# A change to a kernel

A Trainium2 kernel in raw Bass. Each change is traced through the code before it is run; then its result is given, and at the end why.

## The inputs

The reference program's inputs, by name, type and shape:

~~~text
x: float32 [64, 128, 256]
ctx_1024: float32 [64, 128, 256]
L0_xattn_igate_w: float32 [4, 768]
L0_xattn_igate_b: float32 [4]
L0_xattn_fgate_w: float32 [4, 768]
L0_xattn_fgate_b: float32 [4]
L0_xattn_out_w: float32 [256]
L0_ffn_weight: float32 [256, 256]
L1_xattn_Wq: float32 [256, 256]
L1_xattn_Wkv: float32 [256, 512]
L1_ffn_w_gate: float32 [1024, 256]
L1_ffn_w_up: float32 [1024, 256]
L1_ffn_w_down: float32 [256, 1024]
~~~

## The kernel

This version passes the check below. Parts that the changes do not touch are left out, as marked.

~~~python
from contextlib import ExitStack
import concourse.bass as bass
from concourse import mybir
P = 128
B = 64
E = 256
NH = 4
DH = E // NH
EC = E // P
GB = 4
NG = B // GB
INNER = 1024
IC = INNER // P
HEAD_ROOT = 8.0
AUG = DH + 1
VG = E + 2 * NH + NH
BANKS = 8
LN_EPS = 1e-5
NORM_EPS = 1e-8
Q_EPS = 1e-5
ROUND = 12582912.0
OFFSET = 1536.0
DEPTH = 3
CODE = 8388608.0 + 0x6600
ALU = mybir.AluOpType
ACT = mybir.ActivationFunctionType
AX = mybir.AxisListType
F32 = mybir.dt.float32
F16 = mybir.dt.float16
BF16 = mybir.dt.bfloat16
STAGES = ("TB", "TC", "DX", "MB", "QK", "T1", "F0", "UA", "TX", "UB", "VG", "T2", "SC", "TA", "GA", "WT", "O",
          "WG", "WU", "WD")
NEW = {"TC", "TX", "VG", "GA", "TA"}
MID = {"TB", "DX", "MB", "QK", "UA", "UB"}
OLD = {"T1", "F0", "T2", "SC", "WT", "O"}
WEIGHTS = {"W0", "WG", "WU", "WD"}
USES = {"KQ": 2, "GT": 1, "TB": 1, "TC": 2, "TX": 2, "UA": 2, "UB": 2, "TA": 1, "GA": 1, "GQ": 1, "MB": 1, "WS": 1, "W0": 1, "WG": 2, "WU": 2,
        "WD": 2}
def uses(stages):
    return [(s, i) for s in stages for i in range(USES.get(s, GB))]
def stages(*groups):
    return [s for s in STAGES if any(s in g for g in groups)]
FIRST = uses(("TC", "TX", "KQ", "GQ", "VG", "GT", "GA", "TA"))
SECOND = uses(("TB", "TC", "DX", "MB", "QK", "WS", "UA", "TX", "UB", "W0", "VG", "TA", "GA"))
BODY = uses(stages(NEW, MID, OLD))
WEIGHTS_AT = {0: "WG", 1: "WU", 2: "WD"}
def body(z):
    return uses(stages(NEW, MID, OLD, {WEIGHTS_AT[z]} if z in WEIGHTS_AT else ()))
def half(b):
    return ("UA" if b < GB // 2 else "UB"), b % (GB // 2)
class Banks:
    def __init__(self, order, start):
        count = [sum(1 for i in range(start) if i % BANKS == k) for k in range(BANKS)]
        self.at = {}
        self.stages = list(dict.fromkeys(stage for stage, _ in order))
        for i, use in enumerate(order):
            k = (start + i) % BANKS
            count[k] += 1
            self.at[use] = (k, count[k])
    def __call__(self, stage, i=0):
        return self.at[(stage, i)]
class Places:
    def __init__(self, places, count):
        self.at = {}
        self.stages = tuple(places)
        for stage, banks in places.items():
            for i, k in enumerate(banks):
                count[k] += 1
                self.at[(stage, i)] = (k, count[k])
    def __call__(self, stage, i=0):
        return self.at[(stage, i)]
    def part(self, *stages):
        some = Places({}, None)
        some.at, some.stages = self.at, stages
        return some
def last_places():
    start = len(FIRST) + len(SECOND) + sum(len(body(z)) for z in range(NG - 2))
    count = [sum(1 for i in range(start) if i % BANKS == k) for k in range(BANKS)]
    one, two = (4, 5, 6, 7), (0, 1, 2, 3)
    a = Places({"TB": (6,), "DX": (7, 0, 1, 2), "MB": (3,), "QK": (4, 5, 6, 7), "T1": two, "UA": (4, 5), "UB": (6, 7),
                "F0": two, "T2": one, "SC": one, "WT": one, "O": one}, count)
    b = Places({"T1": two, "F0": two, "T2": two, "SC": two, "WT": two, "O": two}, count)
    return a, b
assert (len(FIRST) + len(SECOND) + sum(len(body(z)) for z in range(NG - 2))) % BANKS == 6
def build(nc, x, ctx_in, ig_w, ig_b, fg_w, fg_b, out_w, w0, wq, wkv, w_gate, w_up, w_down, out):
    rows_q = nc.dram_tensor("rows_q", [B, P, E], BF16, kind="Internal").ap()
    with ExitStack() as ctx:
        def sb(name, shape, dt=F32):
            return ctx.enter_context(nc.sbuf_tensor(name, shape, dt))
        def sem(name):
            return ctx.enter_context(nc.semaphore(name))
        banks = ctx.enter_context(nc.psum_tensor("bank", [P, BANKS, 512], F32))
        ps = [banks[:, k, :] for k in range(BANKS)]
        ident = sb("ident", [P, P])
        ident_h = sb("ident_h", [P, P], F16)
        upto = sb("upto", [P, P])
        before = sb("before", [P, P])
        ones = sb("ones", [P, P])
        minus_half = sb("minus_half", [P, 16])
# ... lines 100 to 109 left out
        WX = sb("WX", [P, EC, VG])
        WGQ = sb("WGQ", [P, EC, 32])
# ... lines 112 to 114 left out
        GT = sb("GT", [P, EC, E])
        W0T = sb("W0T", [P, EC, E])
        WGU = sb("WGU", [P, EC, 2, INNER], BF16)
        WD = sb("WD", [P, IC, E], F16)
        head_scale = sb("head_scale", [P, E])
        mean_abs = sb("mean_abs", [P, 4])
        mean_inv = sb("mean_inv", [P, 4])
        part_abs = sb("part_abs", [P, 4])
        w0_mean = sb("w0_mean", [P, EC])
        gt_mean = sb("gt_mean", [P, EC])
        raw = sb("raw", [P, 8, E])
        wtmp = sb("wtmp", [P, 8, E])
        grow = sb("grow", [2 * NH, 3 * E])
        gsum = sb("gsum", [2 * NH, E])
        brow = sb("brow", [1, 2 * NH])
        brow_at = sb("brow_at", [1, GB, 32])
        orow = sb("orow", [1, E])
        xg = sb("xg", [P, 2, GB, E])
        cg = sb("cg", [P, 2, GB, E])
        qn = sb("qn", [P, GB, E])
        qcT = [sb(f"qcT{p}", [P, 2 * EC, GB, P]) for p in range(2)]
        keyT = [sb(f"keyT{p}", [P, EC, GB * P]) for p in range(2)]
        vg = [sb(f"vg{r}", [P, GB, VG]) for r in range(3)]
        vaug = [sb(f"vaug{p}", [P, GB, NH, AUG]) for p in range(2)]
        spl = [sb(f"spl{p}", [P, P], BF16) for p in range(2)]
        thr = [sb(f"thr{p}", [P, GB * NH]) for p in range(2)]
        gates = sb("gates", [P, GB, 2 * NH])
        gneg = sb("gneg", [P, GB, NH])
        gabs = sb("gabs", [P, GB, NH])
        gexp = sb("gexp", [P, GB, NH])
        glog = sb("glog", [P, GB, NH])
        nlf = sb("nlf", [P, GB, 32])
        igr = sb("igr", [P, GB, 32])
        am = sb("am", [P, P])
        am_run = sb("am_run", [P, P])
        ncs = sb("ncs", [P, P])
        r1 = sb("r1", [P, P])
# ... lines 152 to 154 left out
        D = sb("D", [P, GB, NH, P])
        C = sb("C", [P, GB, NH, P])
# ... lines 157 to 180 left out
        rs = [sb(f"rs{i}", [P, GB]) for i in range(4)]
        def flat(t):
            names = " ".join("abc"[:len(t.shape) - 1])
            return t[tuple(slice(None) for _ in t.shape)].rearrange(f"p {names} -> p ({names})")
        def rows(t, n, dt=F32):
            return flat(t).bitcast(dt).rearrange("p (r n) -> p r n", n=n) if dt != F32 else \
                flat(t).rearrange("p (r n) -> p r n", n=n)
        w_qk, w_qkT = x1T, hh
        w_raw = [x2T[:, 0:2, :], raw[:, :, :], nrm[:, :, :], wtmp[:, :, :]]
        full = [sem(f"full{k}") for k in range(BANKS)]
        clear = [sem(f"clear{k}") for k in range(BANKS)]
        wload = [sem(f"wload{i}") for i in range(8)]
        consts = sem("consts")
# ... lines 194 to 203 left out
        x_in = [sem(f"x_in{p}") for p in range(2)]
        c_in = [sem(f"c_in{p}") for p in range(2)]
        x_out = sem("x_out")
        stats = [sem(f"stats{i}") for i in range(4)]
# ... lines 208 to 211 left out
        shift_ready = [sem(f"shift_ready{i}") for i in range(4)]
        mean_rstd = [sem(f"mean_rstd{i}") for i in range(4)]
        d_exp = sem("d_exp")
        d_cut = sem("d_cut")
        u_copied = sem("u_copied")
        hstep = sem("hstep")
        h_var = sem("h_var")
        h_rstd = sem("h_rstd")
        h_out = sem("h_out")
        h_scaled = sem("h_scaled")
        hchain = sem("hchain")
        x1_ready = sem("x1_ready")
        x2_ready = sem("x2_ready")
        x3_ready = sem("x3_ready")
        vaug_ready = sem("vaug_ready")
        gstep = sem("gstep")
        g_exp = sem("g_exp")
        g_log = sem("g_log")
        g_ready = sem("g_ready")
        am_copied = sem("am_copied")
        am_ready = sem("am_ready")
        sstep = sem("sstep")
        spl_ready = sem("spl_ready")
        m_ready = sem("m_ready")
        thr_ready = sem("thr_ready")
        row_maxed = sem("row_maxed")
        maxed = sem("maxed")
        exped = sem("exped")
        inved = sem("inved")
        FB = 4
        fx = [xg[:, 0, :, :], xg[:, 1, :, :], cg[:, 0, :, :], cg[:, 1, :, :]]
        fn = raw[:, 0:GB, :]
        fr = raw[:, GB:2 * GB, :]
        famax = sb("famax", [P, FB])
        fscale = sb("fscale", [P, FB])
        fs127 = sb("fs127", [P, FB])
        back = sb("back", [P, B, 2])
        fback = sb("fback", [P, 2, FB, 2])
        fq = sb("fq", [P, GB, E], BF16)
        fqT = sb("fqT", [P, FB, EC, P], BF16)
        fsil = flat(D).rearrange("p (i n) -> p i n", i=2)
        fh = [flat(vg[k])[:, 0:INNER + 1] for k in (1, 2)]
        fhr = flat(wtmp).rearrange("p (i n) -> p i n", i=2)
        fhr_low = fhr.bitcast(F16).rearrange("p i (n w) -> p i n w", w=2)[:, :, :, 0]
        fhT = sb("fhT", [P, 2, INNER], F16)
        w_tern = [rows(fqT, E, F16)[:, 0:2, :]]
        w_low = {n: w_raw[n].bitcast(F16).rearrange("p r (n w) -> p r n w", w=2)[:, :, :, 0] for n in (1, 2, 3)}
        hmax = sb("hmax", [P, FB])
        hinv = sb("hinv", [P, FB])
        hscale = sb("hscale", [P, FB])
        hback = sb("hback", [P, FB])
        fy = nrm[:, 0:2, :]
        fo = [x1, x2]
        f_in = [sem(f"f_in{p}") for p in range(4)]
        f_out = [sem(f"f_out{p}") for p in range(2)]
        f_n = sem("f_n")
        f_am = sem("f_am")
        f_sc = sem("f_sc")
        f_r = sem("f_r")
        f_q = sem("f_q")
        x_turned = [sem(f"x_turned{s}") for s in range(FB)]
        q_out = sem("q_out")
        f_back = sem("f_back")
        f_hm = sem("f_hm")
        f_guard = sem("f_guard")
        f_hinv = sem("f_hinv")
        f_hs = sem("f_hs")
        f_hback = sem("f_hback")
        f_hr = sem("f_hr")
        f_y = sem("f_y")
        f_done = sem("f_done")
        fsc1 = sem("fsc1")
        g_full, g_clear = sem("g_full"), sem("g_clear")
        u_full, u_clear = sem("u_full"), sem("u_clear")
        h_full, h_clear = sem("h_full"), sem("h_clear")
        o_full, o_clear = sem("o_full"), sem("o_clear")
        held = {"dve": sem("held_dve"), "pool": sem("held_pool"), "sp": sem("held_sp")}
        def hold(name, eng, semaphore, value):
            eng.wait_ge(semaphore, value)
            eng.sem_inc(held[name], 1)
        bG, bU, bank_o = 4, 6, [ps[2], ps[3]]
        gate, up = (banks[:, k:k + 2, :].rearrange("p k n -> p (k n)") for k in (bG, bU))
        bank_h = [ps[k].bitcast(F16) for k in (0, 1)]
        x2_last, x3_last = hh, qn
        block = ctx.enter_context(nc.Block())
        def grp(t, g):
            return t[bass.ds(g * GB, GB), :, :].rearrange("b s e -> s b e")
        def schedule(eng, turn):
            turn(Banks(FIRST, 0), 0, None, None, None, None, 0, 0)
            turn(Banks(SECOND, len(FIRST)), 1, 0, None, None, None, 1, 1)
            at = len(FIRST) + len(SECOND)
            for z in range(NG - 2):
                y, w = (z - k if z >= k else None for k in (1, 2))
                turn(Banks(body(z), at), z + 2, z + 1, z, y, w, z % 2, (z + 2) % 3)
                at += len(body(z))
        fore, aft = last_places()
        @block.sync
        def _(sp):
# ... lines 310 to 314 left out
            sp.dma_start(orow[:, :], out_w.rearrange("(o n) -> o n", o=1)).then_inc(wload[0], 16)
            sp.dma_start(cg[:, 0, :, :], grp(ctx_in, 0)).then_inc(c_in[0], 16)
            sp.dma_start(WX[:, :, 0:E], wkv[:, E:].rearrange("(c p) n -> p c n", p=P)).then_inc(wload[6], 16)
            sp.dma_start(w_qk[:, 0:2, :], wq.rearrange("(c p) n -> p c n", p=P)).then_inc(wload[1], 16)
            sp.dma_start(w_qk[:, 2:4, :], wkv[:, 0:E].rearrange("(c p) n -> p c n", p=P)).then_inc(wload[1], 16)
            sp.dma_start(w_raw[0], w0.rearrange("(c p) n -> p c n", p=P)).then_inc(wload[2], 16)
            sp.dma_start(w_raw[1], w_gate.rearrange("(c p) n -> p c n", p=P)).then_inc(wload[3], 16)
            sp.dma_start(w_raw[2], w_up.rearrange("(c p) n -> p c n", p=P)).then_inc(wload[4], 16)
            sp.dma_start(w_raw[3], w_down.rearrange("(c p) n -> p c n", p=P)).then_inc(wload[5], 16)
            def store(g):
                sp.wait_ge(x3_ready, GB * g + GB)
                sp.dma_start(grp(out, g), x3[:, :, :]).then_inc(x_out, 16)
            def load(g, p):
                sp.wait_ge(vaug_ready, GB * (g - 1))
                sp.dma_start(cg[:, p, :, :], grp(ctx_in, g)).then_inc(c_in[p], 16)
            def load_x(g, p):
                sp.wait_ge(x1_ready, g - 1)
                sp.dma_start(xg[:, p, :, :], grp(x, g)).then_inc(x_in[p], 16)
            sp.dma_start(xg[:, 1, :, :], grp(x, 1)).then_inc(x_in[1], 16)
            sp.dma_start(cg[:, 1, :, :], grp(ctx_in, 1)).then_inc(c_in[1], 16)
            load(2, 0)
            load_x(2, 0)
            with sp.Fori(0, NG // 2 - 2) as j:
                for p in range(2):
                    z = 2 * j + p
                    load(z + 3, 1 - p)
                    load_x(z + 3, 1 - p)
                    store(z)
            load(NG - 1, 1)
            load_x(NG - 1, 1)
            store(NG - 4)
            store(NG - 3)
            sp.wait_ge(q_out, 16 * (NG - 3) + 16)
            def rows_turned(b, s):
                sp.dma_start_transpose(fqT[:, s, :, :], rows_q[b, :, :]).then_inc(x_turned[s], 16)
            for b in range(FB):
                rows_turned(b, b)
            sp.wait_ge(x1_ready, NG)
            sp.wait_ge(vaug_ready, GB * NG)
            sp.wait_ge(x_out, 16 * (NG - 2))
            for g in range(4):
                sp.dma_start(fx[g], grp(out, g)).then_inc(f_in[g], 16)
            store(NG - 2)
            sp.wait_ge(x3_ready, GB * NG)
            sp.dma_start(grp(out, NG - 1), x3_last[:, :, :]).then_inc(x_out, 16)
            def group_out(g):
                sp.wait_ge(f_done, FB * g + FB)
                sp.dma_start(grp(out, g), fo[g % 2][:, :, :]).then_inc(f_out[g % 2], 16)
                if g + 4 < NG:
                    sp.dma_start(fx[g % 4], grp(out, g + 4)).then_inc(f_in[g % 4], 16)
            def ffn_block(i):
                if i + FB < B:
                    hold("sp", sp, u_full, i + 1)
                    rows_turned(i + FB, i % FB)
                if i % FB == FB - 1 and i >= FB:
                    group_out(i // FB - 1)
            for i in range(B):
                for g, at in ((NG - 3, 18), (NG - 2, 36), (NG - 1, 54)):
                    if i == at:
                        sp.wait_ge(f_q, g + 1)
                        sp.dma_start(grp(rows_q, g), fq[:, :, :]).then_inc(q_out, 16)
                if i == FB * (NG - 6):
                    sp.wait_ge(x_out, 16 * NG)
                for g in range(NG - 3, NG):
                    if i == FB * (g - 1):
                        sp.wait_ge(q_out, 16 * (g + 1) + 16)
                ffn_block(i)
            group_out(NG - 1)
            for p in range(2):
                sp.wait_ge(f_out[p], 8 * NG + 16)
        @block.tensor
        def _(pe):
            pe.wait_ge(consts, 1)
            pe.wait_ge(wprep, 1)
            for c in range(EC):
                pe.transpose(ps[6][:, 8 * c:8 * c + 8], grow[:, c * P:(c + 1) * P], ident[0:8, 0:8])
                mm = pe.transpose(ps[6][:, 16 + 8 * c:24 + 8 * c], gsum[:, c * P:(c + 1) * P], ident[0:8, 0:8])
            mm.then_inc(wpe, 1)
            pe.matmul(ps[7][:, 0:1], brow_at[:, :, :].rearrange("o b g -> o (b g)"), ones[0:1, 0:1], start=True, stop=True)
            pe.matmul(ps[7][:, 128:128 + E], ones[0:1, :], orow[:, :], start=True, stop=True).then_inc(wpe, 1)
            def turn(bank, n, m, z, y, w, p, r):
                q = 1 - p
                def open_(stage, i=0):
                    k, value = bank(stage, i)
                    pe.wait_ge(clear[k], value)
                    return ps[k]
                def shut(mm, stage, i=0):
                    mm.then_inc(full[bank(stage, i)[0]], 1)
                def moved(stage, i=0):
                    k, value = bank(stage, i)
                    pe.wait_ge(clear[k], value + 1)
                def gate_rows(o):
                    for i in range(GB // 2):
                        moved("TX", i)
                    for c in range(EC):
                        for b in range(GB):
                            mm = pe.matmul(o[32 * b:32 * b + 32, 3 * P:4 * P], WGQ[:, c, :], qcT[p][:, c, b, :],
                                           start=(c == 0), stop=(c == EC - 1), skip_group_check=True)
                    return mm
                for stage in bank.stages:
                    if stage == "QK":
                        for pair in range(GB // 2):
                            o = [open_("QK", 2 * pair + odd) for odd in range(2)]
                            for i in range(GB):
                                b, c = 2 * pair + i // 2, i % 2
                                mm = [pe.matmul(o[odd][:, i * P:(i + 1) * P],
                                                qcT[q][odd * DH:(odd + 1) * DH, EC + c, b, :],
                                                qcT[q][odd * DH:(odd + 1) * DH, c, b, :],
                                                start=True, stop=True) for odd in range(2)]
                            for odd in range(2):
                                shut(mm[odd], "QK", 2 * pair + odd)
                    if stage == "WS":
                        o = open_("WS")
# ... lines 428 to 458 left out
                    if stage == "TC":
                        pe.wait_ge(c_in[p], 8 * (n - p) + 16)
                        for i in range(GB // 2):
                            o = open_("TC", i)
# ... lines 463 to 467 left out
                    if stage == "TX":
                        for i in range(GB // 2):
                            o = open_("TX", i)
                            pe.wait_ge(qn_ready, GB * n + 2 * i + 2)
                            for c in range(EC):
                                for k in range(2):
                                    mm = pe.transpose(o[:, (2 * c + k) * P:(2 * c + k + 1) * P],
                                                      qn[:, 2 * i + k, c * P:(c + 1) * P], ident[:, :])
                            shut(mm, "TX", i)
                    if stage in ("TA", "TB"):
                        rows_at, turned = (0, qcT[p]) if stage == "TA" else (1, qcT[q])
                        o = open_(stage)
                        if isinstance(n, int) and n == 0:
                            moved("GT")
                        for c in range(EC):
                            mm = pe.matmul(o[:, :], GT[:, c, rows_at * P:(rows_at + 1) * P],
# ... lines 484 to 495 left out
                    if stage == "GT":
                        o = open_("GT")
                        moved("KQ", 0)
                        moved("KQ", 1)
                        for f in range(EC):
                            for c in range(EC):
                                mm = pe.matmul(o[:, f * E:(f + 1) * E], w_qkT[:, 2 + c, f * P:(f + 1) * P],
                                               w_qkT[:, c, :], start=(c == 0), stop=(c == EC - 1))
                        shut(mm, "GT")
                    if stage == "GQ":
                        pe.wait_ge(wcopy, 2)
                        shut(gate_rows(open_("GQ")), "GQ")
                    if stage == "VG":
                        if isinstance(n, int) and n == 0:
                            pe.wait_ge(wload[6], 16)
                        for b in range(GB):
                            o = open_("VG", b)
                            moved("TC", b // 2)
                            for c in range(EC):
                                mm = pe.matmul(o[:, 0:VG], qcT[p][:, EC + c, b, :], WX[:, c, :],
                                               start=(c == 0), stop=(c == EC - 1))
                            if b == GB - 1:
                                moved(*(("GQ", 0) if "GQ" in bank.stages else half(b)))
                                mm = pe.transpose(o[:, 3 * P:4 * P], gate_turned[:, :], ident[:, :])
                            shut(mm, "VG", b)
                    if stage == "GA":
                        o = open_("GA")
                        pe.wait_ge(g_ready, 2 * n + 2)
                        lf = nlf[:, :, :].rearrange("p b r -> p (b r)")
                        ig = igr[:, :, :].rearrange("p b r -> p (b r)")
                        pe.matmul(o[:, 0:P], lf, before[:, :], start=True, stop=False)
                        pe.matmul(o[:, 0:P], ig, ident[:, :], start=False, stop=True)
                        shut(pe.matmul(o[:, P:2 * P], lf, upto[:, :], start=True, stop=True), "GA")
                    if stage == "MB":
                        o = open_("MB")
                        pe.wait_ge(m_ready, m + 1)
                        picked = ident[:, :].rearrange("p (b j) -> p b j", j=32)[:, :, NH:2 * NH]
                        shut(pe.matmul(o[:, 0:16], mT[:, :], picked, start=True, stop=True), "MB")
                    if stage in ("UA", "UB"):
                        for b in range(GB):
                            if half(b)[0] != stage:
# ... lines 537 to 540 left out
                            if b % 2 == 0:
                                moved("QK", b)
                                moved("QK", b + 1)
                            for h in range(NH):
                                mm = pe.matmul(o[:, h * AUG:(h + 1) * AUG], C[:, b, h, :],
                                               vaug[q][:, b, h, :], start=True, stop=True)
                            if b == GB - 1 and n is not None:
                                mm = gate_rows(o)
                            shut(mm, *half(b))
                    if stage in ("T1", "T2"):
                        src = x1 if stage == "T1" else x2_last if z == NG - 1 else x2
                        for b in range(GB):
                            o = open_(stage, b)
# ... lines 554 to 589 left out
            def gate_up(i, s, g):
                pe.wait_ge(x_turned[s], 16 * g + 16)
                for which, (k, clear_k, full_k) in enumerate(((bG, g_clear, g_full), (bU, u_clear, u_full))):
                    pe.wait_ge(clear_k, i + 1)
                    for half in range(2):
                        for c in range(EC):
                            mm = pe.matmul(ps[k + half], fqT[:, s, c, :],
                                           WGU[:, c, which, half * 512:(half + 1) * 512],
                                           start=(c == 0), stop=(c == EC - 1))
                    mm.then_inc(full_k, 1)
            def product_rows(i, s):
                pe.wait_ge(f_hr, i + 1)
                pe.wait_ge(h_clear, i + 1)
                for c in range(IC):
                    mm = pe.transpose(bank_h[s % 2][:, c * P:(c + 1) * P], fhr_low[:, s % 2, c * P:(c + 1) * P], ident_h[:, :])
                mm.then_inc(h_full, 1)
            def down(i):
                pe.wait_ge(o_clear, i + 1)
                o = bank_o[i % 2]
                pe.wait_ge(h_clear, i + 3)
                for c in range(IC):
                    mm = pe.matmul(o[:, 0:E], fhT[:, i % 2, c * P:(c + 1) * P], WD[:, c, :],
                                   start=(c == 0), stop=(c == IC - 1))
                mm.then_inc(o_full, 1)
            def last_rows_out(b):
                k, value = aft("O", b)
                pe.wait_ge(clear[k], value + 1)
# ... lines 617 to 643 left out
        def _(act):
# ... lines 645 to 651 left out
            act.activation(gate_bias[:, :], ps[7][:, 0:1], ACT.Copy)
            act.activation(head_scale[:, :], ps[7][:, 128:128 + E], ACT.Copy, scale=HEAD_ROOT, bias=HEAD_ROOT).then_inc(wcopy, 1)
            def scale_rows(y, batches):
                if 0 in batches:
                    act.wait_ge(f_sc, 2 * y + 2)
                    if not isinstance(y, int) or y > 0:
                        act.wait_ge(f_q, y)
                for b in batches:
                    act.activation(fr[:, b, :], fn[:, b, :], ACT.Identity, scale=fs127[:, b:b + 1],
                                   bias=magic[:, 0:1]).then_inc(f_r, 1)
            def normalise_rows(y, batches=range(GB), src=x3):
                if 0 in batches:
                    act.wait_ge(shift_ready[3], y + 1)
                    if not isinstance(y, int) or y > 0:
                        act.wait_ge(f_r, GB * y)
                for b in batches:
                    act.activation(fn[:, b, :], src[:, b, :], ACT.Identity, scale=rs[3][:, b:b + 1],
                                   bias=shift[3][:, b:b + 1]).then_inc(f_n, 1)
            def whole_rows(g):
                act.wait_ge(f_r, GB * g + GB)
                act.wait_ge(q_out, 16 * g + 16)
                act.activation(fq[:, :, :], fr, ACT.Copy, bias=-CODE).then_inc(f_q, 1)
            def store_rows(g):
                act.wait_ge(f_q, g + 1)
                act.dma_start(grp(rows_q, g), fq[:, :, :]).then_inc(q_out, 16)
# ... lines 677 to 693 left out
            def filled(bank, stage, i=0):
                k, value = bank(stage, i)
                act.wait_ge(full[k], value)
                return ps[k], clear[k]
            def turned_copies(bank, stage, dst):
                for b in range(GB):
                    o, done = filled(bank, stage, b)
                    act.activation(dst[:, b, :], o[:, 0:E], ACT.Copy).then_inc(done, 1)
            def key_copy(bank, stage, dst):
                o, done = filled(bank, stage)
                act.activation(dst, o[:, :], ACT.Copy).then_inc(done, 1)
            def turned_gates(o):
                return act.activation(gate_turned[:, :], o[:, 3 * P:4 * P], ACT.Identity, bias=gate_bias[:, 0:1])
            def products_out(bank, stage, n=None):
                for b in range(GB):
                    if half(b)[0] != stage:
                        continue
                    o, done = filled(bank, *half(b))
                    v = o[:, 0:NH * AUG].rearrange("p (h d) -> p h d", h=NH)
                    act.activation(us[:, b, :, :], v, ACT.Copy)
                    u = act.activation(usq[:, b, :, :], v[:, :, 0:DH], ACT.Square)
                    if b == GB - 1 and n is not None:
                        u = turned_gates(o)
                    u.then_inc(done, 1)
            def decays(bank, q):
                for b in range(GB):
                    o, done = filled(bank, "DX", b)
                    act.activation(D[:, b, :, :], o[:, :].rearrange("p (h s) -> p h s", h=NH),
                                   ACT.Exp).then_inc(done, 1)
                o, done = filled(bank, "MB")
                act.activation(thr[q][:, :], o[:, 0:16], ACT.Exp).then_inc(done, 1)
            def exponentials(bank, z):
                act.wait_ge(maxed, z + 1)
                for b in range(GB):
                    o, done = filled(bank, "SC", b)
                    act.activation(ew[:, b, :], o[:, 0:P], ACT.Exp, scale=rs[2][:, b:b + 1],
                                   bias=negmax[:, b:b + 1], accum_out=esum[:, b:b + 1]).then_inc(done, 1)
            def turned_weights(bank):
                for b in range(GB):
                    o, done = filled(bank, "WT", b)
                    act.activation(ewT[:, b, :], o[:, 0:P], ACT.Copy).then_inc(done, 1)
            def turn(bank, n, m, z, y, w, p, r):
                q = 1 - p
                def rows_normalised():
                    act.wait_ge(shift_ready[0], n + 1)
                    for b in range(GB):
                        act.activation(qn[:, b, :], xg[:, p, b, :], ACT.Identity, scale=rs[0][:, b:b + 1],
                                       bias=shift[0][:, b:b + 1]).then_inc(qn_ready, 1)
                def half_copies(stage, first):
                    for i in range(GB // 2):
                        o, done = filled(bank, stage, i)
                        act.activation(qcT[p][:, first:first + EC, 2 * i:2 * i + 2, :],
                                       o[:, :].rearrange("p (c b s) -> p c b s", c=EC, b=2), ACT.Copy).then_inc(done, 1)
                def weight_copies(stage):
                    for i in range(USES[stage]):
                        o, done = filled(bank, stage, i)
                        dst = (flat(W0T) if stage == "W0" else WGU[:, i, 0, :] if stage == "WG" else
                               WGU[:, i, 1, :] if stage == "WU" else flat(WD)[:, i * INNER:(i + 1) * INNER])
                        if stage == "W0":
                            act.activation(dst, o.bitcast(F16)[:, 0:2 * E], ACT.Identity,
                                           scale=mean_abs[:, 0:1]).then_inc(done, 1)
                        else:
                            act.activation(dst, o.bitcast(F16)[:, 0:INNER], ACT.Copy, bias=-OFFSET).then_inc(done, 1)
                def weight_rounded(n):
                    if n == 1:
                        act.wait_ge(means_ready, 1)
                    act.activation(w_raw[n], w_raw[n], ACT.Identity, scale=mean_inv[:, n:n + 1],
                                   bias=magic[:, 0:1]).then_inc(w_round, 1)
                def vg_copy(b):
                    o, done = filled(bank, "VG", b)
                    v = act.activation(vg[r][:, b, :], o[:, 0:VG], ACT.Copy)
                    if b == GB - 1:
                        v = act.activation(gate_q[:, :, :], o[:, 3 * P:4 * P].rearrange("p (b g) -> p b g", g=32)[:, :, 0:2 * NH],
                                           ACT.Copy)
                    v.then_inc(done, 1)
                starting = isinstance(n, int) and n == 0
                if m is not None:
                    key_copy(bank, "TB", keyT[q][:, 1, :])
                if starting:
                    rows_normalised()
                if n is not None:
                    half_copies("TC", EC)
                if m is not None:
                    decays(bank, q)
                if z is not None:
                    turned_copies(bank, "T1", x1T)
                if n is not None and not starting:
                    rows_normalised()
                if w is not None:
                    whole_rows(w)
                if m is not None:
                    products_out(bank, "UA")
                if n is not None:
                    half_copies("TX", 0)
                if starting:
                    o, done = filled(bank, "GQ")
# ... lines 790 to 795 left out
                if m is not None:
                    products_out(bank, "UB", n)
                if w is not None:
                    store_rows(w)
                if "W0" in bank.stages:
                    weight_copies("W0")
                    weight_rounded(1)
# ... lines 803 to 864 left out
            def silu(i, s, g, p):
                if s == 0:
                    act.wait_ge(f_back, g + 1)
                act.wait_ge(g_full, i + 1)
                act.activation(fsil[:, s % 2, :], gate, ACT.Silu, scale=fback[:, p, s % FB, 0:1]).then_inc(g_clear, 1)
            def product_t(i):
                act.wait_ge(h_full, i + 1)
                act.activation(fhT[:, i % 2, :], bank_h[i % 2], ACT.Copy, bias=-OFFSET).then_inc(h_clear, 1)
            def scale_out(i):
                act.wait_ge(f_hback, i + 1)
                act.wait_ge(o_full, i + 1)
                if i > 1:
                    act.wait_ge(f_done, i - 1)
                act.activation(fy[:, i % 2, :], bank_o[i % 2][:, 0:E], ACT.Identity,
                               scale=hback[:, i % FB:i % FB + 1]).then_inc(o_clear, 1)
# ... lines 880 to 892 left out
        def _(pool):
# ... lines 894 to 924 left out
            def power(i, group):
                if i == 3:
                    pool.wait_ge(aggr[3], GB * group + GB)
                    pool.tensor_scalar(ve[3][:, :], mv[3][:, :, 1], LN_EPS, 1.0, ALU.add, ALU.mult).then_inc(veps[3], 1)
                pool.wait_ge(veps[i], group + 1)
                pool.tensor_tensor(rs[i][:, :], ve[i][:, :], minus_half[:, 0:GB], ALU.pow).then_inc(rstd[i], 1)
            def shifts(i, group):
                pool.wait_ge(rstd[i], group + 1)
                pool.tensor_tensor(shift[i][:, :], mv[i][:, :, 0], rs[i][:, :], ALU.mult).then_inc(mean_rstd[i], 1)
                pool.wait_ge(mean_rstd[i], group + 1)
                pool.tensor_tensor(shift[i][:, :], zero[:, 0:GB], shift[i][:, :],
                                   ALU.subtract).then_inc(shift_ready[i], 1)
            def cut(bank, pair):
                for b in (2 * pair, 2 * pair + 1):
                    k, value = bank("DX", b)
                    hold("pool", pool, clear[k], value + 1)
                    pool.affine_select(out=D[:, b, :, :], in_=D[:, b, :, :], compare_op=ALU.is_ge, fill=0.0,
                                       base=0, pattern=[[0, NH], [1, P]], channel_multiplier=-1).then_inc(d_cut, 1)
            def scale_heads(bank, b):
                k, value = bank(*half(b))
                pool.wait_ge(clear[k], value + 1)
                pool.tensor_tensor(hh[:, b, :].rearrange("p (h d) -> p h d", h=NH), us[:, b, :, 0:DH],
                                   head_scale[:, :].rearrange("p (h d) -> p h d", h=NH),
                                   ALU.mult).then_inc(h_scaled, 1)
            def head_power(m):
                pool.wait_ge(h_var, m + 1)
                pool.tensor_tensor(hr[:, :], hv[:, :], minus_half[:, :], ALU.pow).then_inc(h_rstd, 1)
            def turn(bank, n, m, z, y, w, p, r):
                if "WS" in bank.stages:
                    power(0, n)
                    shifts(0, n)
                if m is not None:
                    cut(bank, 0)
                    cut(bank, 1)
                if z is not None:
                    power(1, z)
                if n is not None and "WS" not in bank.stages:
                    power(0, n)
                    shifts(0, n)
                if y is not None:
                    power(3, y)
                    shifts(3, y)
                if m is not None:
                    scale_heads(bank, 0)
                    scale_heads(bank, 1)
                if z is not None:
                    power(2, z)
                if m is not None:
                    scale_heads(bank, 2)
                    scale_heads(bank, 3)
                    head_power(m)
                if n is not None:
                    for b in range(GB):
                        k, value = bank("VG", b)
                        pool.wait_ge(clear[k], value + 1)
                        mean = vg[r][:, b, E + 2 * NH:VG].unsqueeze(2).broadcast_to([P, NH, DH])
                        pool.tensor_tensor(vaug[p][:, b, :, 0:DH], cg[:, p, b, :].rearrange("p (h d) -> p h d", h=NH),
                                           mean, ALU.subtract).then_inc(vaug_ready, 1)
            schedule(pool, turn)
            cut(fore, 0)
            cut(fore, 1)
            power(1, NG - 2)
            scale_heads(fore, 0)
            scale_heads(fore, 1)
            power(3, NG - 3)
            shifts(3, NG - 3)
            scale_heads(fore, 2)
# ... lines 992 to 998 left out
            def last_rows(i):
                if i == 25:
                    pool.wait_ge(f_n, GB * (NG - 1))
                    power(3, NG - 1)
                if i == 27:
                    shifts(3, NG - 1)
            def product_scales(i):
                s = i % FB
                pool.wait_ge(f_hinv, i + 1)
                pool.tensor_scalar(hscale[:, s:s + 1], hinv[:, s:s + 1], 127.0, None, ALU.mult).then_inc(f_hs, 1)
                if i >= FB:
                    pool.wait_ge(o_clear, i - 1)
                pool.tensor_scalar(hback[:, s:s + 1], hmax[:, s:s + 1], mean_abs[:, 3:4], 1.0 / 127.0,
                                   ALU.mult, ALU.mult).then_inc(f_hback, 1)
            def ffn_round(i):
                if i > 1:
                    pool.wait_ge(h_full, i - 1)
                pool.wait_ge(f_hs, i + 1)
                pool.tensor_scalar(fhr[:, i % 2, :], fh[i % 2][:, 0:INNER], hscale[:, i % FB:i % FB + 1], CODE,
                                   ALU.mult, ALU.add).then_inc(f_hr, 1)
            def ffn_out(i):
                g, s = i // FB, i % FB
                if s == 0:
                    pool.wait_ge(f_out[g % 2], 8 * (g - g % 2) + 16)
                    pool.wait_ge(f_in[g % 4], 4 * (g - g % 4) + 16)
                pool.wait_ge(o_clear, i + 3)
                pool.tensor_tensor(fo[g % 2][:, s, :], fy[:, i % 2, :], fx[g % 4][:, s, :], ALU.add).then_inc(f_done, 1)
            for i in range(B):
                product_scales(i)
# ... lines 1028 to 1034 left out
        def _(dve):
# ... lines 1036 to 1043 left out
            def link(ins):
                chain[0] += 1
                ins.then_inc(hstep, 1)
                dve.wait_ge(hstep, chain[0])
            def statistics(i, src, group):
                for b in range(GB):
                    dve.bn_stats(st[i][:, b, :], src[:, b, :]).then_inc(stats[i], 1)
                hold("dve", dve, stats[i], GB * group + GB)
                for b in range(GB):
                    dve.bn_aggr(mv[i][:, b, :], st[i][:, b, :]).then_inc(aggr[i], 1)
                if i < 3:
                    dve.wait_ge(aggr[i], GB * group + GB)
                    dve.tensor_scalar(ve[i][:, :], mv[i][:, :, 1], LN_EPS, 64.0 if i == 0 else 1.0,
                                      ALU.add, ALU.mult).then_inc(veps[i], 1)
            def row_statistics(src, b):
                dve.bn_stats(st[3][:, b, :], src[:, b, :]).then_inc(stats[3], 1)
            def row_variance(group):
                dve.wait_ge(stats[3], GB * group + GB)
                for b in range(GB):
                    dve.bn_aggr(mv[3][:, b, :], st[3][:, b, :]).then_inc(aggr[3], 1)
            def part_sum(n):
                dve.wait_ge(wload[2 + n], 16)
                dve.tensor_reduce(part_abs[:, n:n + 1], w_raw[n], AX.XY, ALU.add,
                                  apply_absolute_value=True).then_inc(wprep, 1)
            def means(bank):
                k, value = bank("WS")
                dve.wait_ge(full[k], value)
                dve.tensor_scalar(mean_abs[:, 0:1], ps[k][:, 0:1], 1.0 / (E * E), Q_EPS, ALU.mult, ALU.max)
                link(dve.tensor_scalar(mean_abs[:, 1:4], ps[k][:, 1:4], 1.0 / (INNER * E), Q_EPS, ALU.mult, ALU.max))
                link(dve.reciprocal(mean_inv[:, :], mean_abs[:, :]))
                dve.sem_inc(means_ready, 1)
                dve.sem_inc(clear[k], 1)
# ... lines 1076 to 1085 left out
            def clip(n):
                dve.wait_ge(w_round, n)
                dve.tensor_scalar(w_raw[n], w_raw[n], CODE + 1.0, CODE - 1.0, ALU.min, ALU.max).then_inc(tern, 1)
            def row_max(y, batches):
                some = slice(batches[0], batches[-1] + 1)
                dve.wait_ge(f_n, GB * y + batches[-1] + 1)
                dve.tensor_reduce(famax[:, some], fn[:, some, :], AX.X, ALU.max,
                                  apply_absolute_value=True).then_inc(f_am, len(batches))
            def row_scales(y):
                dve.wait_ge(f_am, GB * y + GB)
                dve.tensor_scalar(fscale[:, :], famax[:, :], Q_EPS, 1.0 / 127.0, ALU.max, ALU.mult).then_inc(f_sc, 1)
                dve.wait_ge(f_sc, 2 * y + 1)
                dve.reciprocal(fs127[:, :], fscale[:, :]).then_inc(f_sc, 1)
            def row_back(y):
                dve.tensor_tensor(back[:, bass.ds(y * GB, GB), :], fscale[:, :].unsqueeze(2).broadcast_to([P, GB, 2]),
                                  mean_abs[:, 1:3].unsqueeze(1).broadcast_to([P, GB, 2]), ALU.mult).then_inc(fsc1, 1)
            def row_steps(y):
                row_max(y, range(GB))
                row_scales(y)
                row_back(y)
# ... lines 1106 to 1126 left out
            def filled(bank, stage, i=0):
                k, value = bank(stage, i)
                dve.wait_ge(full[k], value)
                return ps[k], clear[k]
            def moved(bank, stage, i):
                k, value = bank(stage, i)
                dve.wait_ge(clear[k], value + 1)
            def cut_product(bank, m, pair):
                dve.wait_ge(d_cut, GB * m + 2 * pair + 2)
                for odd in range(2):
                    o, done = filled(bank, "QK", 2 * pair + odd)
                    view = [t[:, 2 * pair:2 * pair + 2, odd::2, :] for t in (C, D)]
                    dve.tensor_tensor(view[0], o[:, :].rearrange("p (b h s) -> p b h s", b=2, h=2),
                                      view[1], ALU.mult).then_inc(done, 1)
            def x2_rows(bank, z, dst):
                dve.wait_ge(rstd[1], z + 1)
                for b in range(GB):
                    o, done = filled(bank, "F0", b)
                    dve.scalar_tensor_tensor(out=dst[:, b, :], in0=o[:, 0:E], scalar=rs[1][:, b:b + 1],
                                             in1=x1[:, b, :], op0=ALU.mult, op1=ALU.add).then_inc(done, 1)
# ... lines 1147 to 1163 left out
            def row_maxima(bank, z):
                for b in range(GB):
                    k, value = bank("SC", b)
                    dve.wait_ge(full[k], value)
                    dve.tensor_reduce(rawmax[:, b:b + 1], ps[k][:, 0:P], AX.X, ALU.max,
                                      negate=True).then_inc(row_maxed, 1)
                dve.wait_ge(row_maxed, GB * z + GB)
                dve.wait_ge(rstd[2], z + 1)
                dve.tensor_tensor(negmax[:, :], rawmax[:, :], rs[2][:, :], ALU.mult).then_inc(maxed, 1)
            def heads_out(m, q):
                dve.wait_ge(h_rstd, m + 1)
                dve.wait_ge(h_scaled, GB * m + GB)
                heads = hh[:, :, :].rearrange("p b (h d) -> p (b h) d", h=NH)
                dve.tensor_tensor(heads, heads, hr[:, :].unsqueeze(2).broadcast_to([P, GB * NH, DH]),
                                  ALU.mult).then_inc(h_out, 1)
                dve.wait_ge(h_out, m + 1)
                dve.tensor_tensor(x1[:, :, :], xg[:, q, :, :], hh[:, :, :], ALU.add).then_inc(x1_ready, 1)
            def inverse(bank, z):
                moved(bank, "SC", GB - 1)
                dve.reciprocal(einv[:, :], esum[:, :]).then_inc(inved, 1)
                dve.wait_ge(inved, z + 1)
            def x3_rows(bank, z, src, dst, batches=range(GB)):
                if 0 < z < NG - 1:
                    dve.wait_ge(x_out, 16 * z)
                for b in batches:
                    o, done = filled(bank, "O", b)
                    dve.scalar_tensor_tensor(out=dst[:, b, :], in0=o[:, 0:E], scalar=einv[:, b:b + 1],
                                             in1=src[:, b, :], op0=ALU.mult, op1=ALU.add).then_inc(done, 1)
                    if b == GB - 1:
                        moved(bank, "O", b)
                        dve.sem_inc(x3_ready, GB)
# ... lines 1195 to 1268 left out
            def scales(g, p):
                dve.wait_ge(fsc1, g + 1)
                dve.tensor_copy(fback[:, p, :, :], back[:, bass.ds(g * FB, FB), :]).then_inc(f_back, 1)
# ... lines 1272 to 1333 left out
_INS = ['x', 'ctx_1024', 'L0_xattn_igate_w', 'L0_xattn_igate_b', 'L0_xattn_fgate_w', 'L0_xattn_fgate_b',
        'L0_xattn_out_w', 'L0_ffn_weight', 'L1_xattn_Wq', 'L1_xattn_Wkv', 'L1_ffn_w_gate', 'L1_ffn_w_up',
        'L1_ffn_w_down']
_OUTS = [((64, 128, 256), 'float32')]
def kernel(**inputs):
# ... lines 1339 to 1344 left out
    for name in _INS:
        a = _np.ascontiguousarray(inputs[name])
        arrays[f"in_{name}_dram"] = a
        args.append(nc.dram_tensor(f"in_{name}_dram", a.shape, _mybir.dt.from_np(a.dtype), kind="ExternalInput").ap())
    for i, (shape, dtype) in enumerate(_OUTS):
        dt = _mybir.dt.from_np(_np.dtype(dtype))
        args.append(nc.dram_tensor(f"out_{i}_dram", shape, dt, kind="ExternalOutput").ap())
# ... lines 1352 to 1355 left out
~~~

## The check

Each version is built for the chip and then run in the instruction-level simulator with its race detector on. The run must end, and the outputs must be finite and agree with the reference within bounds. A version can fail by a data race, a semaphore race, a deadlock, NaN or inf, wrong values, a read of memory that it has not written, or a refusal by the build. The simulator fills memory that was never written with NaN and refuses most reads of bytes that still belong to an earlier tile. The race detector takes semaphore waits and drains, with what follows from them, as order. Queue order serves between TensorE's matmuls and transposes, except in the row-tile case below; on another engine it does not order a compute instruction's write after an earlier compute instruction's read, whatever the distance. It also counts as data races, when nothing orders them, two engines on one PSUM bank and 32-partition quadrant, reads included; two matmuls from different row tiles of one tiling mode into one bank and quadrant; and two Pool instructions in which different Q7 cores both read or both write the same 16 partitions, the cores being counted from each operand's start partition. A wait on an engine's compute instruction covers its earlier compute instructions. Most reads of SBUF or PSUM bytes last written under another tensor's name are refused, padding included.

## Change 1, to the kernel above

~~~diff
--- before.py
+++ after.py
@@ -28,9 +28,10 @@
 F32 = mybir.dt.float32
 F16 = mybir.dt.float16
 BF16 = mybir.dt.bfloat16
+U16 = mybir.dt.uint16
 STAGES = ("TB", "TC", "DX", "MB", "QK", "T1", "F0", "UA", "TX", "UB", "VG", "T2", "SC", "TA", "GA", "WT", "O",
           "WG", "WU", "WD")
-NEW = {"TC", "TX", "VG", "GA", "TA"}
+NEW = {"TX", "VG", "GA", "TA"}
 MID = {"TB", "DX", "MB", "QK", "UA", "UB"}
 OLD = {"T1", "F0", "T2", "SC", "WT", "O"}
 WEIGHTS = {"W0", "WG", "WU", "WD"}
@@ -76,12 +77,12 @@
 def last_places():
     start = len(FIRST) + len(SECOND) + sum(len(body(z)) for z in range(NG - 2))
     count = [sum(1 for i in range(start) if i % BANKS == k) for k in range(BANKS)]
-    one, two = (4, 5, 6, 7), (0, 1, 2, 3)
-    a = Places({"TB": (6,), "DX": (7, 0, 1, 2), "MB": (3,), "QK": (4, 5, 6, 7), "T1": two, "UA": (4, 5), "UB": (6, 7),
+    one, two = (0, 1, 2, 3), (4, 5, 6, 7)
+    a = Places({"TB": (2,), "DX": (3, 4, 5, 6), "MB": (7,), "QK": (0, 1, 2, 3), "T1": two, "UA": (0, 1), "UB": (2, 3),
                 "F0": two, "T2": one, "SC": one, "WT": one, "O": one}, count)
     b = Places({"T1": two, "F0": two, "T2": two, "SC": two, "WT": two, "O": two}, count)
     return a, b
-assert (len(FIRST) + len(SECOND) + sum(len(body(z)) for z in range(NG - 2))) % BANKS == 6
+assert (len(FIRST) + len(SECOND) + sum(len(body(z)) for z in range(NG - 2))) % BANKS == 2
 def build(nc, x, ctx_in, ig_w, ig_b, fg_w, fg_b, out_w, w0, wq, wkv, w_gate, w_up, w_down, out):
     rows_q = nc.dram_tensor("rows_q", [B, P, E], BF16, kind="Internal").ap()
     with ExitStack() as ctx:
@@ -133,6 +134,7 @@
         cg = sb("cg", [P, 2, GB, E])
         qn = sb("qn", [P, GB, E])
         qcT = [sb(f"qcT{p}", [P, 2 * EC, GB, P]) for p in range(2)]
+        ctx_halves = sb("ctx_halves", [P, 2, GB * E], U16)
         keyT = [sb(f"keyT{p}", [P, EC, GB * P]) for p in range(2)]
         vg = [sb(f"vg{r}", [P, GB, VG]) for r in range(3)]
         vaug = [sb(f"vaug{p}", [P, GB, NH, AUG]) for p in range(2)]
@@ -224,6 +226,9 @@
         x2_ready = sem("x2_ready")
         x3_ready = sem("x3_ready")
         vaug_ready = sem("vaug_ready")
+        ctx_split = sem("ctx_split")
+        ctx_turned = sem("ctx_turned")
+        ctx_joined = sem("ctx_joined")
         gstep = sem("gstep")
         g_exp = sem("g_exp")
         g_log = sem("g_log")
@@ -255,6 +260,7 @@
         fhr_low = fhr.bitcast(F16).rearrange("p i (n w) -> p i n w", w=2)[:, :, :, 0]
         fhT = sb("fhT", [P, 2, INNER], F16)
         w_tern = [rows(fqT, E, F16)[:, 0:2, :]]
+        halves_turned = flat(fhT).bitcast(U16).rearrange("p (w k t) -> p w k t", w=2, t=P)
         w_low = {n: w_raw[n].bitcast(F16).rearrange("p r (n w) -> p r n w", w=2)[:, :, :, 0] for n in (1, 2, 3)}
         hmax = sb("hmax", [P, FB])
         hinv = sb("hinv", [P, FB])
@@ -278,7 +284,7 @@
         f_hs = sem("f_hs")
         f_hback = sem("f_hback")
         f_hr = sem("f_hr")
-        f_y = sem("f_y")
+        f_last = sem("f_last")
         f_done = sem("f_done")
         fsc1 = sem("fsc1")
         g_full, g_clear = sem("g_full"), sem("g_clear")
@@ -289,9 +295,9 @@
         def hold(name, eng, semaphore, value):
             eng.wait_ge(semaphore, value)
             eng.sem_inc(held[name], 1)
-        bG, bU, bank_o = 4, 6, [ps[2], ps[3]]
+        bG, bU, bank_o = 0, 2, [ps[6], ps[7]]
         gate, up = (banks[:, k:k + 2, :].rearrange("p k n -> p (k n)") for k in (bG, bU))
-        bank_h = [ps[k].bitcast(F16) for k in (0, 1)]
+        bank_h = [ps[k].bitcast(F16) for k in (4, 5)]
         x2_last, x3_last = hh, qn
         block = ctx.enter_context(nc.Block())
         def grp(t, g):
@@ -330,17 +336,25 @@
             def load_x(g, p):
                 sp.wait_ge(x1_ready, g - 1)
                 sp.dma_start(xg[:, p, :, :], grp(x, g)).then_inc(x_in[p], 16)
+            def ctx_transposes(g):
+                hold("sp", sp, ctx_split, 2 * g - 2)
+                for w in range(2):
+                    sp.dma_start_transpose(halves_turned[:, w, :, :].bitcast(BF16),
+                                           ctx_halves[:, w, :].bitcast(BF16)).then_inc(ctx_turned, 16)
             sp.dma_start(xg[:, 1, :, :], grp(x, 1)).then_inc(x_in[1], 16)
             sp.dma_start(cg[:, 1, :, :], grp(ctx_in, 1)).then_inc(c_in[1], 16)
             load(2, 0)
+            ctx_transposes(2)
             load_x(2, 0)
             with sp.Fori(0, NG // 2 - 2) as j:
                 for p in range(2):
                     z = 2 * j + p
                     load(z + 3, 1 - p)
+                    ctx_transposes(z + 3)
                     load_x(z + 3, 1 - p)
                     store(z)
             load(NG - 1, 1)
+            ctx_transposes(NG - 1)
             load_x(NG - 1, 1)
             store(NG - 4)
             store(NG - 3)
@@ -379,9 +393,12 @@
                     if i == FB * (g - 1):
                         sp.wait_ge(q_out, 16 * (g + 1) + 16)
                 ffn_block(i)
-            group_out(NG - 1)
+            for s in range(FB):
+                sp.wait_ge(f_done, B - FB + s + 1)
+                sp.dma_start(out[B - FB + s, :, :], fo[(NG - 1) % 2][:, s, :]).then_inc(f_last, 16)
             for p in range(2):
-                sp.wait_ge(f_out[p], 8 * NG + 16)
+                sp.wait_ge(f_out[p], 8 * NG + 16 - 16 * p)
+            sp.wait_ge(f_last, 16 * FB)
         @block.tensor
         def _(pe):
             pe.wait_ge(consts, 1)
@@ -510,7 +527,10 @@
                             pe.wait_ge(wload[6], 16)
                         for b in range(GB):
                             o = open_("VG", b)
-                            moved("TC", b // 2)
+                            if "TC" in bank.stages:
+                                moved("TC", b // 2)
+                            elif b == 0:
+                                pe.wait_ge(ctx_joined, 2 * n - 2)
                             for c in range(EC):
                                 mm = pe.matmul(o[:, 0:VG], qcT[p][:, EC + c, b, :], WX[:, c, :],
                                                start=(c == 0), stop=(c == EC - 1))
@@ -771,7 +791,7 @@
                     key_copy(bank, "TB", keyT[q][:, 1, :])
                 if starting:
                     rows_normalised()
-                if n is not None:
+                if "TC" in bank.stages:
                     half_copies("TC", EC)
                 if m is not None:
                     decays(bank, q)
@@ -949,6 +969,19 @@
             def head_power(m):
                 pool.wait_ge(h_var, m + 1)
                 pool.tensor_tensor(hr[:, :], hv[:, :], minus_half[:, :], ALU.pow).then_inc(h_rstd, 1)
+            def split_ctx(g):
+                pg = g % 2
+                pool.wait_ge(c_in[pg], 8 * (g - pg) + 16)
+                if g > 2:
+                    pool.wait_ge(ctx_turned, 32 * (g - 2))
+                for w in range(2):
+                    src = flat(cg).bitcast(U16).rearrange("p (q i w) -> p q i w", q=2, w=2)[:, pg, :, w]
+                    pool.tensor_copy(ctx_halves[:, w, :], src).then_inc(ctx_split, 1)
+            def join_ctx(g):
+                pool.wait_ge(ctx_turned, 32 * (g - 1))
+                for w in range(2):
+                    dst = qcT[g % 2][:, EC:2 * EC, :, :].bitcast(U16).rearrange("p c b (t w) -> p b c t w", w=2)[:, :, :, :, w]
+                    pool.tensor_copy(dst, halves_turned[:, w, :, :].rearrange("p (b c) t -> p b c t", c=EC)).then_inc(ctx_joined, 1)
             def turn(bank, n, m, z, y, w, p, r):
                 if "WS" in bank.stages:
                     power(0, n)
@@ -961,6 +994,8 @@
                 if n is not None and "WS" not in bank.stages:
                     power(0, n)
                     shifts(0, n)
+                if z is not None and n is not None:
+                    join_ctx(n)
                 if y is not None:
                     power(3, y)
                     shifts(3, y)
@@ -973,6 +1008,8 @@
                     scale_heads(bank, 2)
                     scale_heads(bank, 3)
                     head_power(m)
+                if n is not None and 1 <= n < NG - 1:
+                    split_ctx(n + 1)
                 if n is not None:
                     for b in range(GB):
                         k, value = bank("VG", b)
~~~

### Trace

1. The diff in order.
 - U16 dtype; TC leaves NEW, so the bodies lose two bank uses.
 - `last_places` swaps its groups and rotates its banks by four; the assertion becomes 2.
 - New tensor `ctx_halves` [P, 2, 1024] U16.
 - New semaphores `ctx_split`, `ctx_turned`, `ctx_joined`; `f_y` becomes `f_last`.
 - New view `halves_turned` over `fhT`.
 - Feed-forward banks: bG 0, bU 2, bank_o 6 and 7, bank_h 4 and 5.
 - sp: `ctx_transposes` in three places; the last group stored row by row.
 - PE: VG waits on `ctx_joined` when TC is absent; ACT: TC copies only when TC exists.
 - Pool: `split_ctx` and `join_ctx`, and where they are called.

2. Bank count. FIRST is 2+2+2+1+4+1+1+1 = 14. SECOND is 1+2+4+1+4+1+2+2+2+1+4+1+1 = 26. A body was 48 uses and is now 8+14+24 = 46; WG, WU and WD add 6 in all. 14·46+6+40 = 690, and 690 mod 8 = 2, so the assertion holds. The old start residue was 6, so every place moves by four: TB 6→2, DX (7,0,1,2)→(3,4,5,6), MB 3→7, QK (4..7)→(0..3), UA and UB likewise. `one`, `two`, bG, bU, bank_h and bank_o move by the same four. The tail is a relabelling of what it was. Hidden tail lines (617 to 643 among them) are not visible; the printed ones go through `fore`, `aft`, `ps` and these names.

3. Can the shorter ring deadlock? In a middle body (z = 5) the previous tail is WT×4, O×4. TB reuses WT0's bank, DX0..2 take WT1..3, DX3 O0, MB O1, QK0 and QK1 O2 and O3, QK2 TB, QK3 DX0, T1 DX1..3 and MB. From F0 on, eight-back neighbours are as before. Each predecessor is cleared by ACT or DVE work that precedes the new use: `key_copy` and `decays` come before `turned_copies`. After SECOND (tail UB1, W0, VG×4, TA, GA) the first body's QK0 and QK1 take TA and GA, both needed earlier anyway. After a WG tail QK0 and QK1 take WG0 and WG1. No cycle. The counters still alternate `full` and `clear` per bank, so two engines stay apart there.

4. Split. In turn n (1 to 14) Pool runs `split_ctx(n + 1)`. g=2: `c_in[0]` ≥ 8·2+16 = 32, which is group 0 plus group 2. g=3: `c_in[1]` ≥ 32. g=15: 8·14+16 = 128, eight odd groups. The source view has 4096 u16 per partition as q=2, i=1024, w=2; the slice is [P,1024], matching `ctx_halves[:, w, :]`. Values are 16-bit integers, below 2^24, so a Pool copy keeps them exactly, and all operands are SBUF. Overwriting `ctx_halves` needs group g−1's transposes done: `ctx_turned` ≥ 32·(g−2) is exactly two times 16 for groups 2..g−1. Closed.

5. Transposes. sp waits `ctx_split` ≥ 2g−2: 2 for g=2, 4 for g=3, 28 for g=15, each the full count. Source [128,1024], destination [P,8,128], two-byte type, issued from SP: the Trainium skill's DMA page asks for HWDGE, an SBUF destination and two-byte data, and warns only about transposing streams on different queues. `rows_turned` is on SP too, so there is one stream. Does the new write of `halves_turned` race the old read? `join_ctx(g-1)` precedes `split_ctx(g)` on Pool in the same turn, and the wait on the split instruction covers earlier Pool work. Could a later pair fill `ctx_turned` early? The pair for g+1 cannot start until the split for g+1, which follows the join's full wait for g. Closed.

6. Join. `ctx_turned` ≥ 32·(g−1): 32, 64, …, 448. Index i in a group is b·256+e, so block k = 2b+c, and `(b c)` with c=2 matches. The destination is [P,4,2,128] of u16 with step two, word w. p in body z is z%2, equal to n%2. Bytes of `qcT[p][:, EC:]` are written under their own name; ACT's TX copies touch channels 0..EC−1 only.

7. Does the join overwrite context that PE still reads? Bytes of group n−2 are last read by TB and QK in turn n−1. Pool's `scale_heads` in turn n−1 waits for ACT to clear UA and UB, whose matmuls follow TB and QK on PE, and matmuls complete in program order. TA of turn n−2 is earlier still. In turn n, TB and QK use the other parity. Ordered for n=2 (turn 1's `scale_heads`) and n=15 alike.

8. Reading the join. VG at b=0 waits `ctx_joined` ≥ 2n−2: 2 for n=2, 28 for n=15, complete for that group; TA comes after VG, and next turn's TB and QK later. Turns 0 and 1 keep TC. Removing TC drops PE's `c_in` wait, which Pool's reads of `cg` for `vaug` rested on; Pool itself now takes that wait in the split one turn earlier. Reload of `cg` waits `vaug_ready` 4(g−1), later in Pool order than the split of group g−2. Hidden readers of `cg` cannot be judged.

9. Waiting cycle with sp? `load(z+3)` needs vaug of turn z+1; the split runs in turn z+2 after `head_power`; then `load_x` and `store(z)`. DVE in turn z+2 needs `store(z-1)`, issued after the split of turn z+1. `join_ctx(n)` needs transposes gated by turn n−1. On Pool, the work before the join is DX cuts and powers, none behind VG. No circle.

10. `fhT` reuse. ACT `product_t(0)` waits `h_full`, from PE after `f_hr`, from Pool's `ffn_round` after the last join. So the alias is ordered, and the tensor name is one. `ctx_halves` adds 4096 bytes per partition; hidden allocations prevent a total.

11. Tail. `group_out(14)` runs at i=63. Row s waits `f_done` ≥ 61+s and stores `fo[1][:, s]` to `out[60+s]`, the same layout as `grp`. `f_out[0]`: initial 16 implied by the g=0 wait, plus eight groups, 144. `f_out[1]`: 16+7·16 = 128 = 144−16. `f_last`: four stores, 64. Later `ffn_out` rows touch other bytes. Out's earlier load of group 15 precedes via `f_in`.

12. Nothing open remains in the printed lines. The riskiest new access is the Pool write into `qcT` while PE works; `pool.wait_ge(clear[k], value + 1)` in the preceding `scale_heads` closes it, and `ctx_joined` closes the reader side. Residual doubt lies in unseen tail lines, space and an SBUF-sourced transpose. The forecast is a pass.

Verdict before the run: it passes the check (chance of passing: 83 in 100).

### Result

The version produced NaN or inf.

~~~text
NonfiniteError: ctx_halves has 491 nan elements, 0.374603271484375%
~~~

## Why change 1 failed

Another version passed the same check. Against the failing version:

~~~diff
--- before.py
+++ after.py
@@ -339,8 +339,8 @@
             def ctx_transposes(g):
                 hold("sp", sp, ctx_split, 2 * g - 2)
                 for w in range(2):
-                    sp.dma_start_transpose(halves_turned[:, w, :, :].bitcast(BF16),
-                                           ctx_halves[:, w, :].bitcast(BF16)).then_inc(ctx_turned, 16)
+                    sp.dma_start_transpose(halves_turned[:, w, :, :],
+                                           ctx_halves[:, w, :]).then_inc(ctx_turned, 16)
             sp.dma_start(xg[:, 1, :, :], grp(x, 1)).then_inc(x_in[1], 16)
             sp.dma_start(cg[:, 1, :, :], grp(ctx_in, 1)).then_inc(c_in[1], 16)
             load(2, 0)
~~~

The view that reads the bytes as floats is the cause. `split_ctx` stores each fp32 context element as two u16 words, and `ctx_transposes` then reads both through `ctx_halves[:, w, :].bitcast(BF16)`. For w=1 that is harmless: the upper word of a finite fp32, read as bf16, keeps its exponent and is finite. For w=0 the word is the low 16 mantissa bits, nearly arbitrary. A bf16 is NaN when its eight exponent bits are all ones and its seven mantissa bits are not all zero.

The message fits: 491 is 0.374603271484375% of 131072 = 128·1024, one half of `ctx_halves`. Uniform words would give 1/256·127/128, about 0.388% or 508. The message does not name the half; w=0 is likely.

The deciding rule, that the simulator rejects nonfinite values in a float-typed DMA operand, is drawn from the message and the repair together: the message names only `ctx_halves` and its NaN elements, and the repair changes only the DMA's views. The repair drops both `.bitcast(BF16)`, so the same bytes move as integers. It removes a wrong type label and alters no value.

On a chip, likely only the checker objects: the Trainium skill's DMA page describes the transpose as reordering data, with casting only where dtypes differ. Not run. That page lists bf16 and fp16 as the two-byte types; the simulator's acceptance of U16 does not settle the chip.

The trace in hindsight. Step 5 went wrong. It said "two-byte type, issued from SP: the Trainium skill's DMA page asks for HWDGE, an SBUF destination and two-byte data" and checked only the element's size. It assumed that a BF16 label on moved bits is neutral, although the check fails a version on NaN or inf. Its words "warns only about transposing streams on different queues" are also too narrow, since that page warns as well about a transpose beside remote writes between cores; the printed lines show no such writes. Step 4 had already noted "16-bit integers" and never asked what those integers mean as bf16.

The printed code showed it: `rearrange("p (q i w) -> p q i w", q=2, w=2)[:, pg, :, w]` takes the low fp32 word at w=0, and the DMA views it as `BF16`. With 131072 words per transpose, several hundred NaN patterns were nearly certain at the first trip, g=2. Step 12 therefore named the wrong riskiest access, the join into `qcT`.

The bank counts, semaphore thresholds and tail totals (690, 32 to 448, 144 and 128) recount correctly. The trace named no second fault.

To carry over. When a change splits fp32 words and moves the pieces under a float dtype, work out which bit patterns the low piece can form as that dtype, since this check rejects NaN in a DMA operand even when only bytes are moved.
